# A change to a kernel

A Trainium2 kernel in Tile. Each change is traced through the code before it is run; then its result is given, and at the end why.

## The kernel

This version passes the check below. Parts that the changes do not touch are left out, as marked.

~~~python
from contextlib import ExitStack
from itertools import cycle
import concourse.bass as bass
import concourse.tile as tile
from concourse import mybir
from concourse.masks import make_identity, make_upper_triangular
from concourse._compat import with_exitstack
F32 = mybir.dt.float32
U32 = mybir.dt.uint32
I32 = mybir.dt.int32
AF = mybir.ActivationFunctionType
ALU = mybir.AluOpType
# ... lines 13 to 18 stand in the diff
TB = 256
TOPK = 2
@with_exitstack
def kernel_body(ctx: ExitStack, tc: tile.TileContext, a: dict, out: bass.AP):
    nc = tc.nc
    x = a["x"].rearrange("b t c -> (b t) c")
    y_out = out.rearrange("b t c -> (b t) c")
    T, C = x.shape
    H = a["Wg"].shape[1]
    D = C // H
    KC = C // P
    KCONV = a["conv_w"].shape[2]
    HALO = KCONV - 1
    FF = a["Wgate"].shape[1]
    NF = FF // P
    E, _, I = a["w_gate"].shape
    SI = a["sw_gate"].shape[1]
    GU = 2 * I
    WE = KC * GU + 2 * C
    NS = SI // P
    TAIL = SI - NS * P
    NT = TB // P
    NB = T // TB
    NH = NT * H
    NP = NT * TOPK
    assert T % TB == 0 and NT == 2 and KC == 2 and P < I <= 2 * P and TAIL == 64 and E == 8
    ES = T + P
    NR = T * TOPK // P + E - 1
    ROWS = E * ES + E * P
    const = ctx.enter_context(tc.tile_pool(name="const", bufs=1))
    wpool = ctx.enter_context(tc.tile_pool(name="weights", bufs=1))
    act = ctx.enter_context(tc.tile_pool(name="act", bufs=1))
    attention = ExitStack()
    att = attention.enter_context(
        tc.tile_pool(name="attention", bufs=1, side="right", reuse_waits="tile")
    )
    small = ctx.enter_context(tc.tile_pool(name="small", bufs=2))
    ps = ctx.enter_context(tc.tile_pool(name="ps", bufs=2, space=bass.MemoryType.PSUM))
    BANKS = {"A": 2, "B": 1, "M": 3, "S": 1, "D": 1}
    def psum(part):
        return ps.tile([P, 512], F32, tag=part, name=f"ps{part}", bufs=BANKS[part])
    ident = const.tile([P, P], F32, name="ident")
    make_identity(nc, ident)
    ones = const.tile([P, P], F32, name="ones")
    nc.gpsimd.memset(ones, 1.0)
    neg_half = const.tile([P, NT], F32, name="neg_half")
    nc.gpsimd.memset(neg_half, -0.5)
    earlier = const.tile([P, P], F32, name="earlier")
    make_upper_triangular(nc, earlier, diag=False)
    W = C + 2
    zeros = const.tile([P, W], F32, name="zeros")
    nc.gpsimd.memset(zeros, 0.0)
    nc.gpsimd.memset(zeros[:, C : C + 1], float(T * TOPK))
# ... lines 72 to 78 stand in the diff
    experts_iota = count[:, 0:E]
    first_rows = const.tile([P, E], F32, name="first_rows")
    block_rows = const.tile([P, NR], F32, name="block_rows")
    xs = tc.dram_tile([ROWS, W], F32, name="xs")
    ys = tc.dram_tile([T * TOPK, C], F32, name="ys")
    def in_tokens(ap, b):
        return ap[b * TB : (b + 1) * TB, :].rearrange("(n p) c -> p n c", p=P)
    x_tiles = {}
    def load_x(b):
        x_tiles[b] = act.tile([P, NT, C], F32, tag="x", name=f"x_{b}", bufs=NB)
# ... lines 89 to 101 stand in the diff
    nc.scalar.activation(warm, neg_half, AF.Silu)
    w_qk = att.tile([P, KC, 2 * C], F32, name="w_qk")
    nc.sync.dma_start(w_qk[:, :, C:], in_rows(a["Wk"]))
    w_v = att.tile([P, KC, C], F32, name="w_v")
    nc.sync.dma_start(w_v, in_rows(a["Wv"]))
    w_io = att.tile([P, KC, 2 * C], F32, name="w_io")
    nc.sync.dma_start(w_io[:, :, 0:C], in_rows(a["Wig"]))
    load_x(1)
    w_g_raw = const.tile([P, KC, H], F32, name="w_g_raw")
    nc.sync.dma_start(w_g_raw, in_rows(a["Wg"]))
    nc.sync.dma_start(w_qk[:, :, 0:C], in_rows(a["Wq"]))
# ... lines 113 to 127 stand in the diff
    nc.sync.dma_start(w_o, in_rows(a["Wo"]))
    load_x(2)
    w_gate = wpool.tile([P, KC, FF], F32, name="w_gate")
    nc.sync.dma_start(w_gate, in_rows(a["Wgate"]))
    w_val = wpool.tile([P, KC, FF], F32, name="w_val")
    nc.sync.dma_start(w_val, in_rows(a["Wval"]))
    w_out = wpool.tile([P, NF, C], F32, name="w_out")
    nc.sync.dma_start(w_out, in_rows(a["Wout"]))
    for b in range(3, NB):
        load_x(b)
    s_gu = wpool.tile([P, KC, (2 * NS + 1) * P], F32, name="s_gu")
    for c0, c1, src in (
        (0, NS * P, a["sw_gate"][:, 0 : NS * P]),
        (NS * P, 2 * NS * P, a["sw_up"][:, 0 : NS * P]),
        (2 * NS * P, 2 * NS * P + TAIL, a["sw_up"][:, NS * P :]),
        (2 * NS * P + TAIL, (2 * NS + 1) * P, a["sw_gate"][:, NS * P :]),
    ):
        nc.sync.dma_start(s_gu[:, :, c0:c1], in_rows(src))
    s_down = wpool.tile([P, NS + 1, C], F32, name="s_down")
# ... lines 147 to 153 stand in the diff
            n = src.shape[0]
            pt = psum("S")
            for k in range(KC):
                nc.tensor.transpose(
                    pt[:, k * 16 : k * 16 + n], src[:, k * P : (k + 1) * P], ident[:n, :n]
                )
# ... lines 160 to 195 stand in the diff
            y.bitcast(I32), t.bitcast(I32), -0.5, float(0x5F1FFFF9), ALU.mult, ALU.add
        )
        for by, less in ((-0.703952253, 1.68191391), (-0.50000016, 1.50000048)):
            nc.vector.tensor_tensor(w, y, y, ALU.mult)
            nc.vector.scalar_tensor_tensor(w, w, by, t, ALU.mult, ALU.mult)
            nc.vector.scalar_tensor_tensor(y, w, less, y, ALU.add, ALU.mult)
# ... lines 202 to 215 stand in the diff
        rs = small.tile([P, nt], F32, tag=f"rs{part}", name="ln_rs")
        nc.gpsimd.tensor_scalar(rs, mv[:, :, 1], EPS, None, ALU.add)
        nc.gpsimd.tensor_tensor(rs, rs, neg_half[:, 0:nt], ALU.pow)
        return mv, rs
    def normalize(part, dst, src, mv, rs):
        nt = src.shape[1]
        nb = small.tile([P, nt], F32, tag=f"nb{part}", name="ln_nb")
        nc.vector.scalar_tensor_tensor(nb, mv[:, :, 0], -1.0, rs, ALU.mult, ALU.mult)
        for n in range(nt):
            nc.scalar.activation(
                dst[:, n, :], src[:, n, :], AF.Identity, bias=nb[:, n : n + 1],
                scale=rs[:, n : n + 1],
            )
    def heads(t):
        return t.rearrange("p n (h d) -> p (n h) d", d=D)
    def per_head(s):
        return s.unsqueeze(2).to_broadcast([P, NH, D])
    def over_heads(row):
        return row.unsqueeze(1).to_broadcast([P, NH, D])
    def center(dst, src):
        total = small.tile([P, NH], F32, tag="hn_sum", name="hn_sum")
        nc.vector.tensor_reduce(total, heads(src), AX.X, ALU.add)
# ... lines 238 to 247 stand in the diff
            for n in range(NT):
                nc.tensor.transpose(
                    pt[:, k * TB + n * P : k * TB + (n + 1) * P], src[:, n, k * P : (k + 1) * P],
                    ident,
                )
        return pt.rearrange("p (k t) -> p k t", k=KC)
    def product(po, lhs, rhs):
        for i in range(len(lhs)):
            nc.tensor.matmul(po, lhs[i], rhs[i], start=(i == 0), stop=(i == len(lhs) - 1))
    def tok(n):
        return slice(n * P, (n + 1) * P)
    live = [{} for _ in range(NB)]
    seen = const.tile([P, 2, E], F32, name="seen")
# ... lines 261 to 435 stand in the diff
        rhs = [t["h2T"][:, k, :] for k in range(KC)]
        total = psum("D")
        hids = []
        LAG = 2
        nothing = zeros[:, 0:C].bitcast(mybir.dt.bfloat16)
        nc.tensor.matmul(total, nothing[:, 0:P], nothing, start=True, stop=False)
        def down(f):
            for n in range(NT):
                nc.tensor.matmul(
                    total[:, n * C : (n + 1) * C], hids[f][:, tok(n)], w_out[:, f, :],
                    start=False, stop=(f == NF - 1 and n == NT - 1),
                )
        for f in range(NF):
            po = psum("M")
            product(po[:, 0:TB], [w_gate[:, k, tok(f)] for k in range(KC)], rhs)
            product(po[:, TB:], [w_val[:, k, tok(f)] for k in range(KC)], rhs)
            hid = act.tile([P, TB], F32, tag="hid", name=f"hid_{b}_{f}", bufs=4)
            nc.scalar.activation(hid, po[:, 0:TB], AF.Silu)
            nc.vector.tensor_tensor(hid, hid, po[:, TB:], ALU.mult)
            hids.append(hid)
            if f >= LAG:
                down(f - LAG)
            yield
        for f in range(NF - LAG, NF):
            down(f)
        yield
        nc.vector.tensor_tensor(h1, h1, total.rearrange("p (n c) -> p n c", n=NT), ALU.add)
        mv, rs = scale_of("M", h1)
        yield
        normalize("M", h1, h1, mv, rs)
        nc.gpsimd.tensor_tensor(y, y, h1, ALU.add)
    KEEP_FROM, LATE_FROM, AHEAD = 4, 5, 3
    NG = 2 * NB
    scatters, returns = [], []
    def apart(inst, others):
        for other in others:
            tc.declare_no_dep(inst, other, reason="every pair and every padding has its own rows")
        others.append(inst)
    def after(inst, others):
        for other in others:
            tc.add_manual_dep(
                inst, other.name,
                mybir.DependencyInfo(mybir.DependencyClass.Sync, mybir.DependencyReason.DATA),
                reason="reads rows that it may have written",
            )
    def route(b):
        t = live[b]
        ln = act.tile([P, NT, W], F32, tag="ln3", name=f"ln3_{b}", bufs=2)
        mv, rs = scale_of("R", x_tiles[b])
        yield
        normalize("R", ln[:, :, 0:C], x_tiles[b], mv, rs)
        nc.gpsimd.tensor_copy(ln[:, :, C], first_pair[:, b * NT : (b + 1) * NT])
        yield
        yT = act.tile([P, KC, TB], F32, tag="yT", name=f"yT_{b}", bufs=NB - KEEP_FROM + 1)
        nc.scalar.copy(yT, to_channels("M", ln))
        yield
        po = psum("M")
        for n in range(NT):
            product(
                po[:, n * 16 : n * 16 + E + 1],
                [yT[:, k, tok(n)] for k in range(KC)], [w_r[:, k, :] for k in range(KC)],
            )
        lg = small.tile([P, NT, E + 1], F32, tag="lg", name=f"lg_{b}")
        nc.vector.tensor_copy(
            lg, po[:, 0 : NT * 16].rearrange("p (n e) -> p n e", n=NT)[:, :, 0 : E + 1]
# ... lines 501 to 511 left out
        shape = [P, NP, E]
# ... lines 513 to 530 left out
        at = small.tile([P, NT, TOPK, E], F32, tag="at", name=f"at_{b}")
# ... lines 532 to 538 left out
        rows = small.tile([P, NP], I32, tag="rows", name=f"rows_{b}")
# ... lines 540 to 551 left out
        nc.scalar.activation(th, th, AF.Tanh, scale=0.5)
# ... lines 553 to 556 left out
        t.update(yT=yT, wt=wt)
    part_of = {}
    all_banks = cycle("MAMDBMAS")
    def shared(b, banks=cycle("S")):
# ... lines 561 to 564 left out
        for f in range(NS + 1):
            po = psum(next(banks))
# ... lines 567 to 579 left out
        for n in range(NT):
            pn = psum(next(banks))[:, 0:C]
# ... lines 582 to 585 left out
            gate = t["wt"][:, n, 2:3]
# ... lines 587 to 599 left out
    def tables():
# ... lines 601 to 606 left out
        steps = T // P
        shape = [P, E, steps]
# ... lines 609 to 617 left out
        shape = [P, NR, E]
# ... lines 619 to 623 left out
        of = small.tile([P, NR], F32, tag="of", name="of", bufs=1)
# ... lines 625 to 635 left out
    def number(ap, engine, most):
        return nc.values_load(
            ap, engines=(engine,), min_val=0, max_val=most, skip_runtime_bounds_check_because=why
        )
    def fill(pad_i):
        for e in range(E):
            at = number(pad_i[0:1, e : e + 1], SP, ROWS - P)
            apart(nc.sync.dma_start(xs[bass.ds(at, P), :], zeros).ins, scatters)
    def routed(i, row_i, off_i, of):
        at = number(row_i[0:1, i : i + 1], SP, ROWS - P)
        xb = moe.tile([P, W], F32, tag="xb", name=f"xb_{i}", bufs=4)
        after(nc.sync.dma_start(xb, xs[bass.ds(at, P), :]).ins, scatters)
        pt = psum("A")
# ... lines 649 to 651 left out
        nc.vector.tensor_copy(xT, pt[:, 0 : KC * P].rearrange("p (k t) -> p k t", k=KC))
        pair = small.tile([P, 1], I32, tag="pair", name=f"pair_{i}", bufs=5)
# ... lines 654 to 656 left out
        yield
        off = number(off_i[0:1, i : i + 1], PE, (E - 1) * WE)
        po = psum("M")
        product(
            po[:, 0:GU], [xT[:, k, :] for k in range(KC)],
            [m_w[:, bass.ds(off + k * GU, GU)] for k in range(KC)],
        )
        h = padded[:, i % 2, :]
        nc.scalar.activation(h[:, 0:I], po[:, 0:I], AF.Silu)
        nc.vector.tensor_tensor(h[:, 0:I], h[:, 0:I], po[:, I:GU], ALU.mult)
        yield
        pt = psum("B")
        for k in range(2):
            nc.tensor.transpose(pt[:, tok(k)], h[:, tok(k)], ident)
        hT = moe.tile([P, 2, P], F32, tag="hT", name=f"hT_{i}", bufs=2)
        nc.scalar.copy(hT, pt[:, 0 : 2 * P].rearrange("p (k t) -> p k t", k=2))
        yield
        po = psum("D")
        product(
            po[:, 0:C], [hT[:, 0, :], hT[:, 1, :]],
            [m_w[:, bass.ds(off + KC * GU + k * C, C)] for k in range(2)],
        )
        yb = moe.tile([P, C], F32, tag="yb", name=f"yb_{i}", bufs=2)
        nc.scalar.copy(yb, po[:, 0:C])
# ... lines 681 to 685 left out
    def fetch(b):
        g = [moe.tile([P, NT, C], F32, tag="g", name=f"g{n}_{b}", bufs=NG) for n in range(NT)]
# ... lines 688 to 692 left out
    def combine(b, n, g):
        f_ = part_of[b][:, n, :]
        for j in range(TOPK):
            share = live[b]["wt"][:, n, j : j + 1]
            if b >= LATE_FROM and not j:
                nc.scalar.activation(f_, g[n][:, j, :], AF.Copy, scale=share)
            else:
                nc.vector.scalar_tensor_tensor(f_, g[n][:, j, :], share, f_, ALU.mult, ALU.add)
    def finish(b, halves):
        scales = [(hs, *scale_of("R", part_of[b][:, hs, :])) for hs in halves]
        yield
        for hs, mv, rs in scales:
            f_ = part_of[b][:, hs, :]
            normalize("R", f_, f_, mv, rs)
            nc.vector.tensor_tensor(f_, f_, x_tiles[b][:, hs, :], ALU.add)
            nc.sync.dma_start(in_tokens(y_out, b)[:, hs, :], f_)
    def finish_last(b, n):
        f_ = part_of[b][:, n : n + 1, :]
        mv, rs = scale_of("R", f_)
        nc.vector.tensor_scalar(f_[:, 0, :], f_[:, 0, :], mv[:, 0, 0:1], None, ALU.subtract)
        nc.vector.scalar_tensor_tensor(
            f_[:, 0, :], f_[:, 0, :], rs[:, 0:1], x_tiles[b][:, n, :], ALU.mult, ALU.add
        )
# ... lines 716 to 748 stand in the diff
            closed = True
            attention.close()
            moe = ctx.enter_context(
                tc.tile_pool(name="experts", bufs=1, side="right", reuse_waits="tile")
# ... lines 753 to 756 left out
            for k in range(KC):
                for j, nm in enumerate(("w_gate", "w_up")):
                    c0 = k * GU + j * I
                    nc.sync.dma_start(
                        m_we[:, :, c0 : c0 + I], a[nm][:, k * P : (k + 1) * P, :].rearrange("e p i -> p e i")
                    )
            nc.sync.dma_start(
                m_we[:, :, KC * GU : KC * GU + C], a["w_down"][:, 0:P, :].rearrange("e p h -> p e h")
            )
# ... lines 766 to 772 stand in the diff
        for _ in shared(b, all_banks):
            pass
    padded = moe.tile([P, 2, C], F32, name="padded")
    nc.gpsimd.memset(padded[:, :, I:], 0.0)
    late = {b: shared(b, all_banks) for b in range(LATE_FROM, NB)}
    for _ in range(AHEAD):
        next(late[LATE_FROM])
    blocks = [routed(i, row_i, off_i, of) for i in range(NR)]
    for i in range(NR + 3):
        for lag in range(4):
            if 0 <= i - lag < NR:
                next(blocks[i - lag], None)
    order = (5, 0, 1, 6, 2, 3, 7, 4)
    for b in range(LATE_FROM, NB):
        new_part(b)
    fetched = {b: fetch(b) for b in order}
    jobs = []
    ends = []
    for b in order:
        for n in range(NT):
            jobs.append(lambda b=b, n=n: combine(b, n, fetched[b]))
            if ends:
                jobs.append(ends.pop(0))
        if b < LATE_FROM:
            run = finish(b, [slice(0, NT)])
            ends += [lambda run=run: next(run, None)] * 2
    jobs = iter(jobs + ends)
    def work():
        next(jobs, lambda: None)()
    ends = []
    for b in range(LATE_FROM, NB):
        for step, _ in enumerate(late[b]):
            for run in ends:
                next(run, None)
# ... lines 807 to 809 left out
            if b == NB - 1 and step > NS:
                finish_last(b, step - NS - 1)
        ends.append(finish(b, [slice(0, NT)]))
_ATTN = [
    "x", "Wq", "Wk", "Wv", "Wo", "conv_w", "conv_b", "Wig", "big", "Wog", "bog", "Wg", "bg",
    "vnw", "vnb", "mnw", "mnb", "gnw", "gnb", "ln1w", "ln1b", "ln2w", "ln2b",
# ... lines 816 to 822 left out
def kernel(**inputs):
# ... lines 824 to 828 left out
    for name, short in _INS.items():
        v = _np.ascontiguousarray(inputs[name])
        arrays[f"in_{name}_dram"] = v
        args[short] = nc.dram_tensor(
            f"in_{name}_dram", v.shape, mybir.dt.from_np(v.dtype), kind="ExternalInput"
# ... lines 834 to 839 left out
~~~

## The check

Each version is built for the chip and then run in the instruction-level simulator with its race detector on. The run must end, and the outputs must be finite and agree with the reference within bounds. A version can fail by a data race, a semaphore race, a deadlock, NaN or inf, wrong values, a read of memory that it has not written, or a refusal by the build. The simulator fills memory that was never written with NaN and refuses most reads of bytes that still belong to an earlier tile. Tile gives a tile its slot at its first write; tiles of one tag take their slots in the order in which the code first writes them, while other ready work may be reordered; a deadlock over slots is found when the kernel is built. The race detector takes semaphore waits and drains, with what follows from them, as order. Queue order serves between TensorE's matmuls and transposes, except in the row-tile case below; on another engine it does not order a compute instruction's write after an earlier compute instruction's read, whatever the distance. It also counts as data races, when nothing orders them, two engines on one PSUM bank and 32-partition quadrant, reads included; two matmuls from different row tiles of one tiling mode into one bank and quadrant; and two Pool instructions in which different Q7 cores both read or both write the same 16 partitions, the cores being counted from each operand's start partition. A wait on an engine's compute instruction covers its earlier compute instructions. Most reads of SBUF or PSUM bytes last written under another tensor's name are refused, padding included.

## Change 1, to the kernel above

~~~diff
--- before.py
+++ after.py
@@ -13,6 +13,7 @@
 AX = mybir.AxisListType
 SP, PE = mybir.EngineType.SP, mybir.EngineType.PE
 DVE, POOL = mybir.EngineType.DVE, mybir.EngineType.Pool
+ACT = mybir.EngineType.Activation
 P = 128
 EPS = 1e-5
 L2_EPS = 1e-12
@@ -72,7 +73,6 @@
     first_pair_i = const.tile([P, NB * NT], I32, name="first_pair_i")
     nc.gpsimd.iota(first_pair_i, [[P * TOPK, NB * NT]], base=0, channel_multiplier=TOPK)
     first_pair = const.tile([P, NB * NT], F32, name="first_pair")
-    nc.gpsimd.tensor_copy(first_pair, first_pair_i)
     count_i = const.tile([P, NR], I32, name="count_i")
     nc.gpsimd.iota(count_i, [[1, NR]], base=0, channel_multiplier=0)
     count = const.tile([P, NR], F32, name="count")
@@ -89,13 +89,15 @@
         nc.sync.dma_start(x_tiles[b], in_tokens(x, b))
     def in_rows(ap):
         return ap.rearrange("(k p) n -> p k n", p=P)
-    first, second = ("ln1w", "ln1b", "conv_b"), ("ln2w", "ln2b", "gnw", "gnb", "big", "bog")
-    setup = [act.tile([P, NT, C], F32, tag="h1", name=f"setup{i}", bufs=3) for i in range(2)]
-    first_rows_, second_rows = setup[0][0 : len(first), 0, :], setup[0][0 : len(second), 1, :]
-    bg_row, r_rows = setup[1][0:1, 0, :], setup[1][0 : E + 1, 1, :]
+    first, gate_names = ("ln1w", "ln1b", "conv_b"), ("big", "bog")
+    out_names = ("ln2w", "ln2b", "gnw", "gnb")
+    setup = [act.tile([P, NT, C], F32, tag="h1", name=f"setup{i}", bufs=3) for i in range(3)]
+    in_rows_, gate_rows = setup[0][0 : len(first), 0, :], setup[0][0 : len(gate_names), 1, :]
+    bg_row, out_rows = setup[1][0:1, 0, :], setup[1][0 : len(out_names), 1, :]
+    r_rows = setup[2][0 : E + 1, 0, :]
     load_x(0)
     for r, nm in enumerate(first):
-        nc.scalar.dma_start(first_rows_[r : r + 1, :], a[nm].unsqueeze(0))
+        nc.scalar.dma_start(in_rows_[r : r + 1, :], a[nm].unsqueeze(0))
     conv_w = const.tile([P, KC, KCONV], F32, name="conv_w")
     nc.scalar.dma_start(conv_w, a["conv_w"].rearrange("(k p) o j -> p k (o j)", p=P))
     warm = const.tile([P, NT], F32, name="warm")
@@ -113,15 +115,17 @@
     nc.sync.dma_start(w_io[:, :, C:], in_rows(a["Wog"]))
     bg_raw = const.tile([1, H], F32, name="bg_raw")
     head_rows = {nm: const.tile([P, D], F32, name=nm) for nm in ("vnw", "vnb", "mnw", "mnb")}
-    def load_small():
-        rows = {nm: second_rows[r : r + 1, :] for r, nm in enumerate(second)}
-        for nm in ("big", "bog"):
-            nc.gpsimd.dma_start(rows[nm], a[nm].unsqueeze(0))
+    def load_gate_rows():
+        for r, nm in enumerate(gate_names):
+            nc.gpsimd.dma_start(gate_rows[r : r + 1, :], a[nm].unsqueeze(0))
         nc.gpsimd.dma_start(bg_raw, a["bg"].unsqueeze(0))
-        for nm in second[:-2]:
-            nc.gpsimd.dma_start(rows[nm], a[nm].unsqueeze(0))
-        for nm, tile_ in head_rows.items():
-            nc.gpsimd.dma_start(tile_, a[nm].partition_broadcast(P))
+    def load_rows():
+        for nm in ("vnw", "vnb"):
+            nc.gpsimd.dma_start(head_rows[nm], a[nm].partition_broadcast(P))
+        for r, nm in enumerate(out_names):
+            nc.gpsimd.dma_start(out_rows[r : r + 1, :], a[nm].unsqueeze(0))
+        for nm in ("mnw", "mnb"):
+            nc.gpsimd.dma_start(head_rows[nm], a[nm].partition_broadcast(P))
         nc.gpsimd.dma_start(r_rows[0:E, :], a["router_w"])
         nc.gpsimd.dma_start(r_rows[E : E + 1, :], a["shared_gate_w"].unsqueeze(0))
     w_o = att.tile([P, KC, C], F32, name="w_o")
@@ -147,7 +151,8 @@
     nc.sync.dma_start(s_down[:, 0:NS, :], in_rows(a["sw_down"][0 : NS * P, :]))
     nc.sync.dma_start(s_down[0:TAIL, NS, :], a["sw_down"][NS * P :, :])
     cols_a = const.tile([P, KC, len(first)], F32, name="cols_a")
-    cols_b = const.tile([P, KC, len(second) + 1], F32, name="cols_b")
+    cols_b = const.tile([P, KC, len(gate_names) + 1], F32, name="cols_b")
+    cols_c = const.tile([P, KC, len(out_names)], F32, name="cols_c")
     w_r = const.tile([P, KC, E + 1], F32, name="w_r")
     def to_columns(*groups):
         for src, dst in groups:
@@ -160,36 +165,43 @@
             nc.vector.tensor_copy(
                 dst, pt[:, 0 : KC * 16].rearrange("p (k n) -> p k n", k=KC)[:, :, 0:n]
             )
-    ln1w, ln1b, conv_b = ([cols_a[:, k, r : r + 1] for k in range(KC)] for r in range(len(first)))
-    ln2w, ln2b, gnw, gnb, big_h, bog_h, bg_h = (
-        [cols_b[:, k, r : r + 1] for k in range(KC)] for r in range(len(second) + 1)
+    (ln1w, ln1b, conv_b), (big_h, bog_h, bg_h), (ln2w, ln2b, gnw, gnb) = (
+        [[cols[:, k, r : r + 1] for k in range(KC)] for r in range(cols.shape[2])]
+        for cols in (cols_a, cols_b, cols_c)
     )
     w_g = att.tile([P, KC, C], F32, name="w_g")
     wv_sum = const.tile([P, KC * H], F32, name="wv_sum")
     wv_heads = w_v.rearrange("p k (h d) -> p (k h) d", d=D)
-    def prepare():
+    def center_weights():
         nc.vector.tensor_reduce(wv_sum, wv_heads, AX.X, ALU.add)
         nc.vector.scalar_tensor_tensor(
             wv_heads, wv_sum.unsqueeze(2).to_broadcast([P, KC * H, D]), -1.0 / D, wv_heads,
             ALU.mult, ALU.add,
         )
-        yield
+    def spread_decay():
         nc.vector.tensor_copy(
             w_g.rearrange("p k (h r) -> p k h r", r=D),
             w_g_raw.unsqueeze(3).to_broadcast([P, KC, H, D]),
         )
+    def gate_columns():
         nc.vector.tensor_copy(
             bg_row.rearrange("o (h r) -> o h r", r=D), bg_raw.unsqueeze(2).to_broadcast([1, H, D])
         )
-        last = len(second)
-        to_columns((second_rows, cols_b[:, :, 0:last]), (bg_row, cols_b[:, :, last:]))
-        nc.vector.tensor_scalar(cols_b[:, :, 3:], cols_b[:, :, 3:], 0.5, None, ALU.mult)
-        nc.vector.tensor_scalar(cols_b[:, :, 2:3], cols_b[:, :, 2:3], 2.0, None, ALU.mult)
-        yield
+        to_columns((gate_rows, cols_b[:, :, 0:2]), (bg_row, cols_b[:, :, 2:]))
+        nc.vector.tensor_scalar(cols_b, cols_b, 0.5, None, ALU.mult)
+    def way_out_columns():
+        to_columns((out_rows, cols_c))
+        nc.vector.tensor_scalar(cols_c[:, :, 3:], cols_c[:, :, 3:], 0.5, None, ALU.mult)
+        nc.vector.tensor_scalar(cols_c[:, :, 2:3], cols_c[:, :, 2:3], 2.0, None, ALU.mult)
+    def tables_ready():
         to_columns((r_rows, w_r))
         nc.vector.tensor_copy(count, count_i)
         nc.vector.tensor_scalar(first_rows, experts_iota, float(ES), None, ALU.mult)
         nc.vector.tensor_scalar(block_rows, count, float(P), None, ALU.mult)
+        nc.gpsimd.tensor_copy(first_pair, first_pair_i)
+        nc.gpsimd.memset(seen, 0.0)
+        nc.gpsimd.memset(s_down[TAIL:, NS, :], 0.0)
+        nc.gpsimd.memset(shid[TAIL:, NS, :], 0.0)
     def rsqrt(part, y, t):
         w = small.tile(list(t.shape), F32, tag=f"rw{part}{t.shape[1]}", name="rw")
         nc.vector.tensor_scalar(
@@ -202,14 +214,18 @@
     def stats(part, src):
         nt = src.shape[1]
         st = small.tile([P, nt, 6], F32, tag=f"st{part}", name="ln_st")
-        mv = small.tile([P, nt, 2], F32, tag=f"mv{part}", name="ln_mv")
+        mv = small.tile([P, nt, 2], F32, tag=f"mv{part}", name="ln_mv", bufs=4)
         for n in range(nt):
             nc.vector.bn_stats(st[:, n, :], src[:, n, :])
             nc.vector.bn_aggr(mv[:, n, :], st[:, n, :])
         return mv
-    def behind(engine):
-        traced = nc.cur_bb.bb.instructions
-        return tc.issue_after(next(i for i in reversed(traced) if i.engine == engine))
+    def behind(*engines):
+        traced, held = nc.cur_bb.bb.instructions, ExitStack()
+        for engine in engines:
+            last = next((i for i in reversed(traced) if i.engine == engine), None)
+            if last is not None:
+                held.enter_context(tc.issue_after(last))
+        return held
     def scale_of(part, src):
         mv = stats(part, src)
         nt = src.shape[1]
@@ -238,10 +254,12 @@
         nc.vector.scalar_tensor_tensor(
             heads(dst), per_head(total), -1.0 / D, heads(src), ALU.mult, ALU.add
         )
-    def sum_squares(part, dst, t):
+    def squares(part, t):
         sq = att.tile([P, NT, C], F32, tag=f"sq{part}", name="sq", bufs=2)
         nc.scalar.activation(sq, t, AF.Square)
-        nc.vector.tensor_reduce(dst, heads(sq), AX.X, ALU.add)
+        return sq
+    def head_sums(dst, t):
+        nc.vector.tensor_reduce(dst, heads(t), AX.X, ALU.add)
     def to_channels(part, src):
         pt = psum(part)
         for k in range(KC):
@@ -261,175 +279,214 @@
     shid = act.tile([P, NS + 1, TB], F32, name="shid")
     halo, last = [None], [None]
     def enter(b):
-        xt = x_tiles[b]
-        with behind(DVE) if b else ExitStack():
+        t, xt = live[b], x_tiles[b]
+        def enter_stats():
             mv = stats("L", xt)
-        sc = small.tile([P, 2, NT], F32, tag="sc", name=f"sc_{b}")
-        va = small.tile([P, NT], F32, tag="va", name=f"va_{b}")
-        nc.gpsimd.tensor_scalar(va, mv[:, :, 1], 1.0 + EPS, EPS * EPS, ALU.mult, ALU.add)
-        nc.gpsimd.tensor_tensor(sc[:, 1, :], va, neg_half[:, 0:NT], ALU.pow)
-        inner = sc[:, 1, :]
-        nc.gpsimd.tensor_scalar(sc[:, 0, :], mv[:, :, 1], EPS, None, ALU.add)
-        nc.gpsimd.tensor_tensor(sc[:, 0, :], sc[:, 0, :], neg_half, ALU.pow)
-        back = small.tile([P, NT], F32, tag="back", name=f"back_{b}", bufs=5)
-        nc.gpsimd.tensor_tensor(back, va, inner, ALU.mult)
-        nc.gpsimd.tensor_tensor(back, back, sc[:, 0, :], ALU.mult)
-        yield
-        ln = att.tile([P, NT, C], F32, tag="ln1", name=f"ln1_{b}", bufs=5)
-        normalize("L", ln, xt, mv, inner)
-        live[b].update(ln=ln, back=back)
+            inner = small.tile([P, NT], F32, tag="inner", name=f"inner_{b}", bufs=3)
+            va = small.tile([P, NT], F32, tag="va", name=f"va_{b}", bufs=3)
+            nc.gpsimd.tensor_scalar(va, mv[:, :, 1], 1.0 + EPS, EPS * EPS, ALU.mult, ALU.add)
+            nc.gpsimd.tensor_tensor(inner, va, neg_half, ALU.pow)
+            t.update(mv=mv, inner=inner, va=va)
+        def enter_back():
+            mv, inner, va = t["mv"], t["inner"], t["va"]
+            outer = small.tile([P, NT], F32, tag="outer", name=f"outer_{b}")
+            nc.gpsimd.tensor_scalar(outer, mv[:, :, 1], EPS, None, ALU.add)
+            nc.gpsimd.tensor_tensor(outer, outer, neg_half, ALU.pow)
+            back = small.tile([P, NT], F32, tag="back", name=f"back_{b}", bufs=5)
+            nc.gpsimd.tensor_tensor(back, va, inner, ALU.mult)
+            nc.gpsimd.tensor_tensor(back, back, outer, ALU.mult)
+            t.update(back=back)
+        def enter_norm():
+            ln = att.tile([P, NT, C], F32, tag="ln1", name=f"ln1_{b}", bufs=5)
+            normalize("L", ln, xt, t["mv"], t["inner"])
+            t.update(ln=ln)
+        return enter_stats, enter_back, enter_norm
     def project(b):
-        ln = live[b]["ln"]
-        hT = att.tile([P, KC, HALO + TB], F32, tag="hT", name=f"hT_{b}", bufs=3)
-        if halo[0] is None:
-            nc.gpsimd.memset(hT[:, :, 0:HALO], 0.0)
-        else:
-            nc.gpsimd.tensor_copy(hT[:, :, 0:HALO], halo[0][:, :, TB : TB + HALO])
+        t = live[b]
         banks = cycle("AMAM" if b < 3 else "A")
-        pt = to_channels(next(banks), ln)
-        for k in range(KC):
-            nc.scalar.activation(
-                hT[:, k, HALO:], pt[:, k, :], AF.Identity, bias=ln1b[k], scale=ln1w[k]
-            )
-        if b == 1:
-            nc.gpsimd.memset(seen, 0.0)
-            nc.gpsimd.memset(s_down[TAIL:, NS, :], 0.0)
-            nc.gpsimd.memset(shid[TAIL:, NS, :], 0.0)
-        halo[0] = hT
-        yield
-        xc = att.tile([P, KC, TB], F32, tag="xc", name=f"xc_{b}", bufs=2)
-        for k in range(KC):
-            nc.scalar.activation(
-                xc[:, k, :], hT[:, k, 0:TB], AF.Identity, bias=conv_b[k], scale=conv_w[:, k, 0:1]
-            )
-            for j in range(1, KCONV):
+        ss = {}
+        def hT():
+            hT_ = att.tile([P, KC, HALO + TB], F32, tag="hT", name=f"hT_{b}", bufs=3)
+            if halo[0] is None:
+                nc.gpsimd.memset(hT_[:, :, 0:HALO], 0.0)
+            else:
+                nc.gpsimd.tensor_copy(hT_[:, :, 0:HALO], halo[0][:, :, TB : TB + HALO])
+            pt = to_channels(next(banks), t["ln"])
+            for k in range(KC):
+                nc.scalar.activation(
+                    hT_[:, k, HALO:], pt[:, k, :], AF.Identity, bias=ln1b[k], scale=ln1w[k]
+                )
+            halo[0] = t["hT"] = hT_
+        def tap0():
+            t["xc"] = att.tile([P, KC, TB], F32, tag="xc", name=f"xc_{b}", bufs=2)
+            for k in range(KC):
+                nc.scalar.activation(
+                    t["xc"][:, k, :], t["hT"][:, k, 0:TB], AF.Identity, bias=conv_b[k],
+                    scale=conv_w[:, k, 0:1],
+                )
+        def tap(k, j):
+            def run():
+                xc = t["xc"][:, k, :]
                 nc.vector.scalar_tensor_tensor(
-                    xc[:, k, :], hT[:, k, j : j + TB], conv_w[:, k, j : j + 1], xc[:, k, :],
-                    ALU.mult, ALU.add,
-                )
-        nc.scalar.activation(xc, xc, AF.Silu)
-        yield
-        q = att.tile([P, NT, C], F32, tag="q", name=f"q_{b}", bufs=3)
-        k_ = att.tile([P, NT, C], F32, tag="k", name=f"k_{b}", bufs=2)
-        v = att.tile([P, NT, C], F32, tag="v", name=f"v_{b}", bufs=2)
-        lhs = [[hT[:, k, HALO + n * P : HALO + (n + 1) * P] for k in range(KC)] for n in range(NT)]
-        ss = small.tile([P, 3, NH], F32, tag="ss", name=f"ss_{b}")
-        for j, (dst, w) in enumerate(
-            ((k_, w_qk[:, :, C:]), (v, w_v), (q, w_qk[:, :, 0:C]))
-        ):
-            po = psum(next(banks))
-            for n in range(NT):
-                product(po[:, n * C : (n + 1) * C], lhs[n], [w[:, k, :] for k in range(KC)])
-            po = po.rearrange("p (n c) -> p n c", n=NT)
-            nc.scalar.copy(dst, po)
-            sum_squares("A", ss[:, j, :], dst)
-            if j == 1:
-                nc.vector.tensor_scalar(ss[:, 0, :], ss[:, 0, :], 4.0, 4.0 * L2_EPS, ALU.mult, ALU.add)
-                nc.vector.tensor_scalar(ss[:, 1, :], ss[:, 1, :], 1.0 / D, EPS, ALU.mult, ALU.add)
-                rkv = small.tile([P, 2 * NH], F32, tag="rkv", name=f"rkv_{b}")
-                rsqrt("A", rkv, ss[:, 0:2, :].rearrange("p j n -> p (j n)"))
-            yield
-        eq = small.tile([P, NH], F32, tag="eq", name=f"eq_{b}", bufs=3)
-        nc.gpsimd.tensor_scalar(eq, ss[:, 2, :], D * EPS, D * EPS * L2_EPS, ALU.mult, ALU.add)
-        yield
-        nc.vector.tensor_tensor(heads(v), heads(v), per_head(rkv[:, NH:]), ALU.mult)
-        nc.vector.tensor_tensor(heads(v), heads(v), over_heads(head_rows["vnw"]), ALU.mult)
-        nc.vector.tensor_tensor(heads(v), heads(v), over_heads(head_rows["vnb"]), ALU.add)
-        nc.vector.tensor_tensor(heads(k_), heads(k_), per_head(rkv[:, 0:NH]), ALU.mult)
-        yield
-        nc.vector.tensor_tensor(v, v, k_, ALU.mult)
-        yield
-        gates = []
-        for j, (w, bias) in enumerate(((w_io, big_h), (w_io, bog_h), (w_g, bg_h))):
-            t = att.tile([P, KC, TB], F32, tag=f"gate{j}", name=f"gate{j}_{b}", bufs=4 if j == 1 else 2)
-            po = psum(next(banks))
-            for m in range(KC):
-                c0 = (j % 2) * C + m * P
-                product(
-                    po[:, m * TB : (m + 1) * TB], [w[:, k, c0 : c0 + P] for k in range(KC)],
-                    [xc[:, k, :] for k in range(KC)],
-                )
-            for m in range(KC):
-                nc.scalar.activation(
-                    t[:, m, :], po[:, m * TB : (m + 1) * TB], AF.Tanh, bias=bias[m], scale=0.5
-                )
-            gates.append(t)
-            yield
-        ti, to, gamma = gates
-        nc.gpsimd.tensor_scalar(gamma, gamma, 0.5, 0.5, ALU.mult, ALU.add)
-        live[b].update(v=v, ti=ti, to=to, gamma=gamma, q=q, eq=eq)
+                    xc, t["hT"][:, k, j : j + TB], conv_w[:, k, j : j + 1], xc, ALU.mult, ALU.add
+                )
+            run.__name__ = f"tap{j}{k}"
+            return run
+        def silu():
+            nc.scalar.activation(t["xc"], t["xc"], AF.Silu)
+        def values(name, w, bufs):
+            def run():
+                dst = att.tile([P, NT, C], F32, tag=name, name=f"{name}_{b}", bufs=bufs)
+                po = psum(next(banks))
+                for n in range(NT):
+                    c0 = HALO + n * P
+                    product(
+                        po[:, n * C : (n + 1) * C], [t["hT"][:, k, c0 : c0 + P] for k in range(KC)],
+                        [w[:, k, :] for k in range(KC)],
+                    )
+                nc.scalar.copy(dst, po.rearrange("p (n c) -> p n c", n=NT))
+                t[name], t["sq" + name] = dst, squares("A", dst)
+            run.__name__ = name
+            return run
+        def ksum():
+            ss["kv"] = small.tile([P, 2, NH], F32, tag="ss", name=f"ss_{b}")
+            head_sums(ss["kv"][:, 0, :], t["sqk"])
+            nc.vector.tensor_scalar(
+                ss["kv"][:, 0, :], ss["kv"][:, 0, :], 4.0, 4.0 * L2_EPS, ALU.mult, ALU.add
+            )
+        def vsum():
+            head_sums(ss["kv"][:, 1, :], t["sqv"])
+            nc.vector.tensor_scalar(
+                ss["kv"][:, 1, :], ss["kv"][:, 1, :], 1.0 / D, EPS, ALU.mult, ALU.add
+            )
+            t["rkv"] = small.tile([P, 2 * NH], F32, tag="rkv", name=f"rkv_{b}")
+            rsqrt("A", t["rkv"], ss["kv"].rearrange("p j n -> p (j n)"))
+        def qsum():
+            sq = small.tile([P, NH], F32, tag="ssq", name=f"ssq_{b}")
+            head_sums(sq, t["sqq"])
+            t["eq"] = small.tile([P, NH], F32, tag="eq", name=f"eq_{b}", bufs=3)
+            nc.gpsimd.tensor_scalar(t["eq"], sq, D * EPS, D * EPS * L2_EPS, ALU.mult, ALU.add)
+        def vscale():
+            v, k_ = t["v"], t["k"]
+            nc.vector.tensor_tensor(heads(v), heads(v), per_head(t["rkv"][:, NH:]), ALU.mult)
+            nc.vector.tensor_tensor(heads(v), heads(v), over_heads(head_rows["vnw"]), ALU.mult)
+            nc.vector.tensor_tensor(heads(v), heads(v), over_heads(head_rows["vnb"]), ALU.add)
+            nc.vector.tensor_tensor(heads(k_), heads(k_), per_head(t["rkv"][:, 0:NH]), ALU.mult)
+        def vk():
+            nc.vector.tensor_tensor(t["v"], t["v"], t["k"], ALU.mult)
+        def gate(name, w, off, bias, bufs):
+            def run():
+                g = att.tile([P, KC, TB], F32, tag=name, name=f"{name}_{b}", bufs=bufs)
+                po = psum(next(banks))
+                for m in range(KC):
+                    c0 = off + m * P
+                    product(
+                        po[:, m * TB : (m + 1) * TB], [w[:, k, c0 : c0 + P] for k in range(KC)],
+                        [t["xc"][:, k, :] for k in range(KC)],
+                    )
+                for m in range(KC):
+                    nc.scalar.activation(
+                        g[:, m, :], po[:, m * TB : (m + 1) * TB], AF.Tanh, bias=bias[m], scale=0.5
+                    )
+                if name == "decay":
+                    nc.gpsimd.tensor_scalar(g, g, 0.5, 0.5, ALU.mult, ALU.add)
+                t[name] = g
+            run.__name__ = name
+            return run
+        return (
+            hT, tap0, *(tap(k, j) for k in range(KC) for j in range(1, KCONV)), silu,
+            values("k", w_qk[:, :, C:], 2), ksum, values("v", w_v, 2), vsum,
+            values("q", w_qk[:, :, 0:C], 3), qsum, vscale, vk,
+            gate("gate_in", w_io, 0, big_h, 2), gate("decay", w_g, 0, bg_h, 2),
+            gate("gate_out", w_io, C, bog_h, 4),
+        )
     def remember(b):
         t = live[b]
-        u = t["ti"]
         bank = "S" if b < NB - 1 else "A"
-        nc.vector.scalar_tensor_tensor(u, u, 1.0, to_channels(bank, t["v"]), ALU.add, ALU.mult)
-        mem = att.tile([P, KC, TB], F32, tag="mem", name=f"mem_{b}", bufs=2)
-        for k in range(KC):
-            nc.vector.tensor_tensor_scan(
-                mem[:, k, :], t["gamma"][:, k, :], u[:, k, :],
-                0.0 if last[0] is None else last[0][:, k, TB - 1 : TB], ALU.mult, ALU.add,
-            )
-        last[0] = mem
-        yield
-        pt = psum(bank)
-        for n in range(NT):
+        sm = small.tile([P, NH], F32, tag="sm", name=f"sm_{b}", bufs=2)
+        rm = small.tile([P, NH], F32, tag="rm", name=f"rm_{b}", bufs=2)
+        def scan():
+            u = t["gate_in"]
+            nc.vector.scalar_tensor_tensor(
+                u, u, 1.0, to_channels(bank, t["v"]), ALU.add, ALU.mult
+            )
+            mem = att.tile([P, KC, TB], F32, tag="mem", name=f"mem_{b}", bufs=2)
             for k in range(KC):
-                nc.tensor.transpose(
-                    pt[:, n * C + k * P : n * C + (k + 1) * P], mem[:, k, tok(n)], ident
-                )
-        o = att.tile([P, NT, C], F32, tag="o", name=f"o_{b}", bufs=2)
-        center(o, pt.rearrange("p (n c) -> p n c", n=NT))
-        sm = small.tile([P, NH], F32, tag="sm", name=f"sm_{b}")
-        rm = small.tile([P, NH], F32, tag="rm", name=f"rm_{b}")
-        sum_squares("B", sm, o)
-        nc.vector.tensor_scalar(sm, sm, 1.0 / D, EPS, ALU.mult, ALU.add)
-        rsqrt("B", rm, sm)
-        yield
-        nc.vector.tensor_tensor(heads(o), heads(o), per_head(rm), ALU.mult)
-        nc.vector.tensor_tensor(heads(o), heads(o), over_heads(head_rows["mnw"]), ALU.mult)
-        nc.vector.tensor_tensor(heads(o), heads(o), over_heads(head_rows["mnb"]), ALU.add)
-        yield
-        nc.vector.tensor_tensor(o, o, t["q"], ALU.mult)
-        center(o, o)
-        s2 = small.tile([P, NH], F32, tag="sm", name=f"s2_{b}")
-        r2 = small.tile([P, NH], F32, tag="rm", name=f"r2_{b}")
-        sum_squares("B", s2, o)
-        nc.vector.tensor_tensor(s2, s2, t["eq"], ALU.add)
-        rsqrt("B", r2, s2)
-        nc.vector.tensor_tensor(heads(o), heads(o), per_head(r2), ALU.mult)
-        t.update(o=o)
+                nc.vector.tensor_tensor_scan(
+                    mem[:, k, :], t["decay"][:, k, :], u[:, k, :],
+                    0.0 if last[0] is None else last[0][:, k, TB - 1 : TB], ALU.mult, ALU.add,
+                )
+            last[0] = t["mem"] = mem
+        def memT():
+            pt = psum(bank)
+            for n in range(NT):
+                for k in range(KC):
+                    nc.tensor.transpose(
+                        pt[:, n * C + k * P : n * C + (k + 1) * P], t["mem"][:, k, tok(n)], ident
+                    )
+            t["o"] = att.tile([P, NT, C], F32, tag="o", name=f"o_{b}", bufs=2)
+            center(t["o"], pt.rearrange("p (n c) -> p n c", n=NT))
+            t["sqo"] = squares("B", t["o"])
+        def msum():
+            head_sums(sm, t["sqo"])
+            nc.vector.tensor_scalar(sm, sm, 1.0 / D, EPS, ALU.mult, ALU.add)
+            rsqrt("B", rm, sm)
+        def oscale():
+            o = t["o"]
+            nc.vector.tensor_tensor(heads(o), heads(o), per_head(rm), ALU.mult)
+            nc.vector.tensor_tensor(heads(o), heads(o), over_heads(head_rows["mnw"]), ALU.mult)
+            nc.vector.tensor_tensor(heads(o), heads(o), over_heads(head_rows["mnb"]), ALU.add)
+        def oq():
+            nc.vector.tensor_tensor(t["o"], t["o"], t["q"], ALU.mult)
+            center(t["o"], t["o"])
+            t["sqo"] = squares("B", t["o"])
+        def osum():
+            head_sums(sm, t["sqo"])
+            nc.vector.tensor_tensor(sm, sm, t["eq"], ALU.add)
+            rsqrt("B", rm, sm)
+        def onorm():
+            nc.vector.tensor_tensor(heads(t["o"]), heads(t["o"]), per_head(rm), ALU.mult)
+        return scan, memT, msum, oscale, oq, osum, onorm
     def leave(b):
         t = live[b]
-        o = t["o"]
-        pt = to_channels("B", o)
-        oT = att.tile([P, KC, TB], F32, tag="oT", name=f"oT_{b}", bufs=2)
-        for k in range(KC):
-            nc.scalar.activation(oT[:, k, :], pt[:, k, :], AF.Identity, bias=gnb[k], scale=gnw[k])
-        nc.vector.scalar_tensor_tensor(oT, t["to"], 1.0, oT, ALU.add, ALU.mult)
-        yield
-        po = psum("B")
-        h1 = act.tile([P, NT, C], F32, tag="h1", name=f"h1_{b}", bufs=3)
-        for n in range(NT):
-            pn = po[:, n * C : (n + 1) * C]
-            product(pn, [oT[:, k, tok(n)] for k in range(KC)], [w_o[:, k, :] for k in range(KC)])
-        for n in range(NT):
-            pn = po[:, n * C : (n + 1) * C]
-            nc.vector.scalar_tensor_tensor(
-                h1[:, n, :], t["ln"][:, n, :], t["back"][:, n : n + 1], pn, ALU.mult, ALU.add
-            )
-        yield
-        ln = att.tile([P, NT, C], F32, tag="ln2", name=f"ln2_{b}", bufs=2)
-        mv, rs = scale_of("B", h1)
-        yield
-        normalize("B", ln, h1, mv, rs)
-        yield
-        h2T = act.tile([P, KC, TB], F32, tag="h2T", name=f"h2T_{b}", bufs=2)
-        pt = to_channels("B", ln)
-        for k in range(KC):
-            nc.scalar.activation(
-                h2T[:, k, :], pt[:, k, :], AF.Identity, bias=ln2b[k], scale=ln2w[k]
-            )
-        t.update(h1=h1, h2T=h2T)
+        def oT():
+            pt = to_channels("B", t["o"])
+            oT_ = att.tile([P, KC, TB], F32, tag="oT", name=f"oT_{b}", bufs=2)
+            for k in range(KC):
+                nc.scalar.activation(
+                    oT_[:, k, :], pt[:, k, :], AF.Identity, bias=gnb[k], scale=gnw[k]
+                )
+            nc.vector.scalar_tensor_tensor(oT_, t["gate_out"], 1.0, oT_, ALU.add, ALU.mult)
+            t["oT"] = oT_
+        def h1():
+            po = psum("B")
+            h = act.tile([P, NT, C], F32, tag="h1", name=f"h1_{b}", bufs=3)
+            for n in range(NT):
+                product(
+                    po[:, n * C : (n + 1) * C], [t["oT"][:, k, tok(n)] for k in range(KC)],
+                    [w_o[:, k, :] for k in range(KC)],
+                )
+            for n in range(NT):
+                nc.vector.scalar_tensor_tensor(
+                    h[:, n, :], t["ln"][:, n, :], t["back"][:, n : n + 1],
+                    po[:, n * C : (n + 1) * C], ALU.mult, ALU.add,
+                )
+            t["h1"] = h
+        def ln2_stats():
+            t["ln2"] = scale_of("B", t["h1"])
+        def ln2_norm():
+            ln = att.tile([P, NT, C], F32, tag="ln2", name=f"ln2_{b}", bufs=2)
+            normalize("B", ln, t["h1"], *t["ln2"])
+            t["ln2"] = ln
+        def h2T():
+            h2T_ = act.tile([P, KC, TB], F32, tag="h2T", name=f"h2T_{b}", bufs=2)
+            pt = to_channels("B", t["ln2"])
+            for k in range(KC):
+                nc.scalar.activation(
+                    h2T_[:, k, :], pt[:, k, :], AF.Identity, bias=ln2b[k], scale=ln2w[k]
+                )
+            t["h2T"] = h2T_
+        return oT, h1, ln2_stats, ln2_norm, h2T
     def perceptron(b):
         t = live[b]
         y, h1 = x_tiles[b], t["h1"]
@@ -716,33 +773,53 @@
         nc.sync.dma_start(in_tokens(y_out, b)[:, n : n + 1, :], f_)
     def evenly(n):
         return [(s + 0.5) * NF / n for s in range(n)]
-    turns = (
+    places = {
+        "enter_stats": -4.4, "enter_back": -4.3, "enter_norm": -3.4,
+        "hT": 0.2, "tap0": 0.3, "silu": 0.31, "k": 1.2, "ksum": 1.21, "v": 1.4, "vsum": 1.41,
+        "q": 2.2, "qsum": 2.21, "vscale": 3.3, "vk": 4.3, "gate_in": 3.5, "decay": 4.5,
+        "gate_out": 5.5,
+        "scan": 8.5, "memT": 10.1, "msum": 10.11, "oscale": 11.1, "oq": 12.3, "osum": 12.31,
+        "onorm": 12.32,
+        "oT": 16.6, "h1": 18.6, "ln2_stats": 18.8, "ln2_norm": 19.6, "h2T": 21.2,
+    }
+    places.update({f"tap{j}{k}": 0.3 + 0.001 * (k * KCONV + j) for k in range(KC) for j in range(1, KCONV)})
+    runs = (
+        (perceptron, 3, (*range(NF), 7.8, 7.9, 8.6)),
         (route, 4, (1.4, 2.0, 4.2, 5.2, 5.3, 9.2, 10.2, 10.3)),
-        (leave, 2, (0.6, 2.6, 2.8, 3.6, 5.2)),
-        (remember, 1, (0.5, 2.1, 3.1, 4.3)),
-        (project, 0, (0.2, 0.3, 1.2, 1.4, 2.2, 3.1, 3.3, 4.3, 3.5, 4.5, 5.5, 5.5)),
-        (enter, -1, (3.6, 4.6)),
-        (perceptron, 3, (*range(NF), 7.8, 7.9, 8.6)),
         (shared, NB, evenly(NS + 4)),
     )
-    early = {(enter, 1): (0.25, 0.35), (enter, 2): (0.4, 1.3), (remember, 1): (2.5, 4.1, 5.1, 6.1)}
-    early[route, NB - 1] = (1.4, 2.0, 5.6, 6.6, 6.7, 7.9, 7.9, 7.9)
-    steps = []
-    for order, (part, first, places) in enumerate(turns):
-        for b in range(part is enter, KEEP_FROM if part is shared else NB):
+    last_route = (1.4, 2.0, 5.6, 6.6, 6.7, 7.9, 7.9, 7.9)
+    by_name = {}
+    for b in range(NB):
+        for part in (enter, project, remember, leave):
+            for run in part(b):
+                by_name[run.__name__, b] = run
+    for run in (
+        center_weights, spread_decay, gate_columns, way_out_columns, load_gate_rows, load_rows,
+        tables_ready,
+    ):
+        by_name[run.__name__, 0] = run
+    opening = """
+        enter_stats enter_norm center_weights load_gate_rows hT tap0 enter_stats:1
+        tap10 tap20 tap30 tap11 tap21 tap31 k silu v spread_decay ksum enter_norm:1 load_rows q
+        gate_columns gate_in decay enter_stats:2 vsum hT:1 tap0:1 enter_back vscale vk gate_out scan
+        qsum k:1 tap10:1 tap20:1 way_out_columns memT ksum:1 tap30:1 tap11:1 v:1 enter_back:1 msum enter_norm:2
+        oscale oq q:1 hT:2 tap21:1 tap31:1 silu:1 osum onorm vsum:1 k:2 gate_in:1 oT tap0:2 decay:1 enter_back:2
+        h1 gate_out:1 ln2_stats qsum:1 v:2 ln2_norm ksum:2 vscale:1 h2T q:2 vk:1 tables_ready
+    """
+    to_columns((in_rows_, cols_a))
+    for line in opening.split():
+        name, b = line.rsplit(":", 1) if ":" in line else (line, "0")
+        with behind(DVE, POOL, ACT, PE):
+            by_name.pop((name, int(b)))()
+    steps = [(b * NF + places[name], 0, run) for (name, b), run in by_name.items() if name in places]
+    for order, (part, first, at) in enumerate(runs):
+        for b in range(KEEP_FROM if part is shared else NB):
             run = shared(b, cycle("SAA")) if part is shared else part(b)
-            for place in early.get((part, b), places):
-                if b == NB - 1:
-                    place = min(place, 7.9)
-                steps.append(((b + first) * NF + place, order, run))
-    ready = prepare()
-    steps += [(place, -1, ready) for place in (0.0, 0.9, 12.0)]
+            for place in last_route if part is route and b == NB - 1 else at:
+                place = min(place, 7.9) if b == NB - 1 else place
+                steps.append(((b + first) * NF + place, order + 1, lambda run=run: next(run, None)))
     steps.sort(key=lambda s: s[:2])
-    for _ in enter(0):
-        pass
-    to_columns((first_rows_, cols_a))
-    with behind(POOL):
-        load_small()
     closed = False
     for place, _, run in steps:
         if place >= (NB + 2) * NF and not closed:
@@ -766,7 +843,7 @@
             nc.sync.dma_start(
                 m_we[0 : I - P, :, KC * GU + C :], a["w_down"][:, P:, :].rearrange("e p h -> p e h")
             )
-        next(run, None)
+        run()
     pad_i, row_i, off_i, of = tables()
     fill(pad_i)
     for b in range(KEEP_FROM, LATE_FROM):
~~~

### Trace

1. The hunks in order:
   - `ACT` is a new engine name.
   - The copy into `first_pair` leaves the prologue.
   - Three setup tiles, not two, sit on tag "h1" (bufs=3). Their row views are regrouped.
   - `load_small` splits into `load_gate_rows` and `load_rows`.
   - `cols_b` is split into `cols_b` and `cols_c`.
   - `prepare` is cut into named functions, and four Pool instructions move into `tables_ready`.
   - `mv` gets bufs=4, and `behind` takes several engines.
   - `sum_squares` is cut in two. `enter`, `project`, `remember` and `leave` return closures instead of being generators.
   - The schedule becomes `places`, `runs` and a hand-ordered `opening`. `next(run, None)` becomes `run()`.

2. Setup tiles. Could "h1" run out? setup0 is first written by the scalar DMAs. setup1 and setup2 are first written in `load_rows` (`out_rows`, then `r_rows`), and `bg_row` is written later in `gate_columns`. Three slots hold them. `h1_0` comes late in `opening`. Its slot is setup0's, whose last readers are `to_columns((in_rows_, cols_a))` and `gate_columns`, both traced earlier. setup1 is last read by `way_out_columns`, also earlier than `h1`. setup2 is last read in `tables_ready`, before `h1_1` at 8+18.6. No slot is requested ahead of its release.

3. Columns. Do the scales keep their meaning? Before, columns 3 onward (gnb, big, bog, bg) took 0.5 and column 2 (gnw) took 2.0. Now `cols_b` (big, bog, bg) takes 0.5 whole, and `cols_c` has gnb at 3 and gnw at 2. The unpack gives three, three and four names against widths 3, 3 and 4. The factors are the same.

4. Names. `by_name.pop((name, int(b)))` needs exact keys. `tap` sets `f"tap{j}{k}"`, and `opening` uses tap10 to tap31, so KCONV must be 4. With the spacing, `0.3 + 0.001 * (k * KCONV + j)` reaches 0.307, under silu's 0.31. KCONV's value is not printed. If it were below 4, tap30 would be a missing key, and nothing points that way. No key occurs twice. Every leftover name has a place, so `if name in places` drops nothing.

5. The value of NF. The old `(enter, -1, 3.6)` is b*NF - 4.4 only for NF=8. `remember` at 0.5 becoming 8.5 and `leave` at 0.6 becoming 16.6 also say 8. With 8, `perceptron(b)` starts at 8b+24 and `h2T` sits at 8b+21.2, so `t["h2T"]` exists. FF is not printed, but the old places (`min(place, 7.9)`, `7.8, 7.9, 8.6` after `range(NF)`) also fit 8.

6. Producers before readers, in `opening`:
   - `cols_a` is filled before the loop, for `hT` and `tap0`.
   - `center_weights` precedes `v`, and `spread_decay` precedes `decay`.
   - `load_gate_rows` and `gate_columns` precede `gate_in`.
   - `load_rows` precedes `vscale` (vnw, vnb) and `oscale` (mnw, mnb).
   - `way_out_columns` precedes `oT`.
   - `enter_back` precedes `h1`.
   
   `tables_ready` ends the list and writes `count`, `first_pair`, `w_r`, `seen` and the tails of `s_down` and `shid`. `route(0)` starts at 33.4. No reader is traced ahead of its writer.

7. Tag "sqA", bufs=2, now has its reader in a separate function. Can a third square wait for a reader that `behind` holds later? First writes run k0, v0, q0, k1, v1, q1, k2, v2, q2. q0 needs `ksum`:0, k1 needs `vsum`:0, v1 needs `qsum`:0, q1 needs `ksum:1`, k2 needs `vsum:1`, v2 needs `qsum:1` and q2 needs `ksum:2`. Each stands earlier in the text. Afterwards `vsum:2` at 17.41 and `qsum:2` at 18.21 come before `k:3` at 25.2. No cycle arises.

8. Other tags of two slots:
   - "k": k2 needs `vk`:0, which is earlier; k3 (25.2) needs `vk:1`, which is in the opening.
   - "v": v2 needs `scan`:0, earlier; v3 (25.4) needs `scan:1` (16.5).
   - "xc": `tap0:2` needs `gate_out`:0, earlier.
   - "gate_in" and "decay": block 2 (19.5, 20.5) needs `scan`:0, and block 3 (27.5) needs `scan:1`.
   - "mem": block b is last read by `scan` of b+1 at 8b+16.5, before b+2 writes at 8b+24.5.
   - "o": `memT` of b+1 at 8b+18.1 follows `oT` of b at 8b+16.6.
   - "rkv" and "ss": `vsum:1` and `ksum:1` find a second slot, and the next users come after `vscale`.
   
   Three-slot tags: `inner`, `va` and "hT" for block 3 first write at 19.6 or later, after all of the opening. "q" and "eq" free at 8b+12.31, before the reuse three blocks on. All these close.

9. `sm` and `rm`: eight `tile()` calls per tag are made while `by_name` is filled, on two slots. A slot is taken at the first write, in `msum`, at 8b+10.11. The last use of b is `onorm` at 8b+12.32, before `msum` of b+2. First writes go up in b. `osum` rewrites `sm` and `rm` under the same tile after `msum` and `oscale` read them, which Tile's tracked dependencies order.

10. PSUM. Each closure allocates, fills and drains its bank inside one call, so "S" with one buffer never has two holders in trace order. `next(banks)` goes A, M, A, M in call order. The perceptron's "D" tile lives across calls, and its read at place 7.9 precedes the next block's start at 8.0. For the last block 8.6 still becomes 7.9. `h2T` of NB-1 at 8NB+13.2 is before the close of attention at 8NB+16.

11. `behind` on four engines only adds edges from later traced instructions to an earlier one. Steps 2 and 7 to 9 show every slot release pointing the same way, so no loop forms. The loads on SP traced before `opening` wait for no slot. Whether nested `issue_after` blocks combine is not printed. If only the innermost held, fewer hints would remain, and data dependencies would still hold.

12. Pool. `memset(s_down[TAIL:...])` and `memset(shid[TAIL:...])` start at partition 64, so their Q7 cores count from there. The neighbours (`seen`, `first_pair`) are other bytes. The Trainium skill's GPSIMD reference warns that consecutive Pool instructions are no barrier between cores, but that needs shared bytes, and none are shared. `outer`, `inner` and `back` all start at partition 0, so each core reads what it wrote.

13. Arithmetic. The gates use `w_io` at 0 with big, `w_g` at 0 with bg, and `w_io` at C with bog, as before. `scan` uses `gate_in` and `decay`, and `oT` uses `gate_out`. `qsum` keeps `D * EPS` and `D * EPS * L2_EPS`. The halo chain is called in block order 0, 1, 2, then 3 onward by place. Values are unchanged. Growth is a few 32-byte slots.

14. Weighing. The riskiest new access is the square of q0 on a tag of two slots under fixed engine order, and `ksum` standing before `q` closes it. What remains is unprinted: KCONV, NF, and how the builder takes nested ordering blocks and many early `tile()` calls. The forecast is a pass.

Verdict before the run: it passes the check (chance of passing: 85 in 100).

### Result

The version passed the check.

## Why change 1 passed

A near version deadlocked:

~~~text
DeadlockException: Deadlock detected!
Tile psD_1039 (needed by I-1040, InstMatmult from kernel.py::498) is waiting for a slot of tag 'D' of pool 'ps' (bufs=1); all of that tag's slots are held by psD_743.
Tile ln_mv_318 (needed by I-320, InstBNStatsAggregate from kernel.py::220) is waiting for a slot of tag 'mvL' of pool 'small' (bufs=2); all of that tag's slots are held by ln_mv_196, ln_mv_228.
Tile ln_st_921 (needed by I-923, InstBNStats from kernel.py::219) is waiting for a slot of tag 'stL' of pool 'small' (bufs=2); all of that tag's slots are held by ln_st_317, ln_st_687.
[cut]
~~~

From that version to this one:

~~~diff
--- before.py
+++ after.py
@@ -215,5 +215,5 @@
         nt = src.shape[1]
         st = small.tile([P, nt, 6], F32, tag=f"st{part}", name="ln_st")
-        mv = small.tile([P, nt, 2], F32, tag=f"mv{part}", name="ln_mv")
+        mv = small.tile([P, nt, 2], F32, tag=f"mv{part}", name="ln_mv", bufs=4)
         for n in range(nt):
             nc.vector.bn_stats(st[:, n, :], src[:, n, :])
~~~

The riskiest place is tag `mvL`. `opening` runs `enter_stats` for blocks 0, 1 and 2 before the first `enter_back`. `enter_back` still reads block 0's tile through `nc.gpsimd.tensor_scalar(outer, mv[:, :, 1], EPS, None, ALU.add)`. Block 1's `mv` also awaits its own `enter_back:1`, so three tiles are live at once.

The near version differs only in lacking `bufs=4`, so the tag had the pool's two slots. Its message says `ln_mv_318` waits while `ln_mv_196` and `ln_mv_228` hold both; these are likely blocks 2, 0 and 1. The release needs block 0's `enter_back`, traced after `enter_stats:2` and held behind it by `with behind(DVE, POOL, ACT, PE)`, so the wait closes on itself. The `stL` and `psD` lines are likely consequences.

With four slots the third tile finds one free. `enter_stats:3` comes at 24 - 4.4 = 19.6, after the whole opening, where `enter_back:2` has already been traced.

The rule for taking slots comes from the message and the check's text: a slot is given at the first write, and first writes of a tag follow code order; a slot frees only after its tile's last access, which for `mv` here is a read. In the old kernel `enter` traced every stat-scale reader of `mv` before its first `yield`, leaving only `normalize` for the next step.

On a chip. No chip run of this version is shown, and a pass in the simulator leaves that open.

The trace in hindsight. The forecast was right, but the deciding tag was never counted. Step 1 notes "`mv` gets bufs=4", and no later step asks why.

Step 11 is false: "Steps 2 and 7 to 9 show every slot release pointing the same way". Those steps never cover `mvL`, which has three live tiles in `opening`.

Step 14 names q0's square as riskiest; `mvL` was the place a near version actually broke.

The other recounted places hold (25.2, 16.5, 19.6, 8b+12.31). Step 12 sets the Q7 hazard aside because "that needs shared bytes", but the check's text speaks of different cores on the same 16 partitions. The memsets from partition 64 and the full-height `memset(seen, 0.0)` fit that wording, so the step did not rule the hazard out; the old kernel traced the same three memsets in a row. Step 10's "A, M, A, M" holds only for blocks 0 to 2, since `cycle("AMAM" if b < 3 else "A")` gives the later ones bank A alone. The pass shows that KCONV, NF, the nested ordering blocks and the early `tile()` calls do no harm in this build; it does not show whether the nested blocks combine. Steps 4, 5 and 11 leaned on unprinted values or builder behaviour.

To carry over. When a generator is split into closures run in a hand-written order, count for each tag the tiles whose last reader is traced after later first writes, and compare with `bufs`, including tags whose `bufs` the change itself raises.
